# A change to a kernel

A Trainium2 kernel in Tile. Each change is traced through the code before it is run; then its result is given, and at the end why.

## The inputs

From the reference program:

~~~python
kernel_name = 'mk_prb_d1_jaxref_r4_55c6e7'
~~~

The reference program's inputs, by name, type and shape:

~~~text
L0_attn_hidden_states: float32 [4, 2048, 256]
L0_attn_Wq: float32 [256, 256]
L0_attn_Wk: float32 [256, 256]
L0_attn_Wv: float32 [256, 256]
L0_attn_conv_q: float32 [256, 4]
L0_attn_conv_k: float32 [256, 4]
L0_attn_conv_v: float32 [256, 4]
L0_attn_W_init: float32 [1, 16, 16, 16]
L0_attn_ln_gamma: float32 [16]
L0_attn_ln_beta: float32 [16]
L0_attn_Wg: float32 [256, 256]
L0_attn_Wo: float32 [256, 256]
L0_ffn_Wr: float32 [256, 16]
L0_ffn_br: float32 [16]
L0_ffn_W1: float32 [16, 256, 256]
L0_ffn_b1: float32 [16, 256]
L0_ffn_g1: float32 [16, 256]
L0_ffn_be1: float32 [16, 256]
L0_ffn_W2: float32 [16, 256, 256]
L0_ffn_b2: float32 [16, 256]
~~~

## The kernel

This version passes the check below.

~~~python
from contextlib import ExitStack
import concourse.bass as bass
import concourse.tile as tile
from concourse import mybir
from concourse.masks import make_identity
from concourse._compat import with_exitstack
FP = mybir.dt.float32
I32 = mybir.dt.int32
AF = mybir.ActivationFunctionType
ALU = mybir.AluOpType
AX = mybir.AxisListType
PSUM = bass.MemoryType.PSUM
DRAM = bass.MemoryType.DRAM
PE = mybir.EngineType.PE
DVE = mybir.EngineType.DVE
P = 128
LN_EPS = 1e-5
L2_EPS = 1e-12
@with_exitstack
def titans_moe_kernel(
    ctx: ExitStack,
    tc: tile.TileContext,
    x, Wq, Wk, Wv, conv_q, conv_k, conv_v, W_init, ln_gamma, ln_beta, Wg, Wo,
    Wr, br, W1, b1, g1, be1, W2, b2,
    out,
):
    nc = tc.nc
    B, L, D = x.shape
    N = B * L
    H = W_init.shape[1]
    DK = W_init.shape[2]
    E = Wr.shape[1]
    KS = conv_q.shape[1]
    HALO = KS - 1
    BLK = 512
    NB = N // BLK
    BPB = L // BLK
    NC = BLK // P
    NTT = N // P
    HH = H // 2
    NS = (2 * N + E * (P - 1)) // P
    xf = x.rearrange("b l d -> (b l) d")
    of = out.rearrange("b l d -> (b l) d")
    const = ctx.enter_context(tc.tile_pool(name="const", bufs=1))
    keep = ctx.enter_context(tc.tile_pool(name="keep", bufs=1))
    dram = ctx.enter_context(tc.tile_pool(name="dram", bufs=1, space=DRAM))
    xn_d = dram.tile([N, D], FP, name="xn_d")
    slot_d = dram.tile([P * NS, 1], I32, name="slot_d")
    ys_d = dram.tile([P * NS, D], FP, name="ys_d")
    ident = const.tile([P, P], FP, name="ident")
    make_identity(nc, ident)
    nhalf = const.tile([P, P], FP, name="nhalf")
    nc.gpsimd.memset(nhalf, -0.5)
    blk = [keep.tile([P, 2 * BLK], FP, name=f"blk{i}") for i in range(NB)]
    xnT = [t.rearrange("p (a t) -> p a t", a=2) for t in blk]
    res = [t.rearrange("p (c d) -> p c d", c=NC) for t in blk]
    tok = const.tile([P, NTT], I32, name="tok")
    nc.gpsimd.iota(tok, pattern=[[P, NTT]], base=0, channel_multiplier=1)
    addr_i = const.tile([P, 2, NTT], I32, name="addr_i")
    pos_i = const.tile([P, 2, NTT], I32, name="pos_i")
    wts = const.tile([P, 2, NTT], FP, name="wts")
    et_i = const.tile([1, NS], I32, name="et_i")
    g1T = const.tile([P, E, 4], FP, name="g1T")
    with ExitStack() as ph:
        rp = ph.enter_context(tc.tile_pool(name="rt", bufs=1))
        logit = rp.tile([P, NTT, E], FP, name="logit")
        with ExitStack() as ph1:
            lp = ph1.enter_context(tc.tile_pool(name="ln", bufs=3))
            ptr = ph1.enter_context(tc.tile_pool(name="ptr", bufs=4, space=PSUM))
            plg = ph1.enter_context(tc.tile_pool(name="plg", bufs=2, space=PSUM))
            wr = rp.tile([P, 2, E], FP, name="wr")
            nc.scalar.dma_start(out=wr, in_=Wr.rearrange("(a p) e -> p a e", p=P))
            brb = rp.tile([P, E], FP, name="brb")
            nc.scalar.dma_start(out=brb, in_=br.partition_broadcast(P))
            zero_i = rp.tile([P, NS], I32, name="zero_i")
            nc.gpsimd.memset(zero_i, 0)
            nc.scalar.dma_start(
                out=slot_d.rearrange("(p s) o -> p (s o)", p=P), in_=zero_i
            )
            for i in range(NB):
                rows = bass.ts(i, BLK)
                xt = lp.tile([P, NC, D], FP, name="xt")
                nc.sync.dma_start(
                    out=xt, in_=xf[rows, :].rearrange("(c p) d -> p c d", p=P)
                )
                st = lp.tile([P, NC, 6], FP, name="st")
                mv = lp.tile([P, NC, 2], FP, name="mv")
                for c in range(NC):
                    nc.vector.bn_stats(st[:, c, :], xt[:, c, :])
                    nc.vector.bn_aggr(mv[:, c, :], st[:, c, :])
                ve = lp.tile([P, NC], FP, name="ve")
                nc.vector.tensor_scalar(ve, mv[:, :, 1], LN_EPS, None, ALU.add)
                rs = lp.tile([P, NC], FP, name="rs")
                nc.gpsimd.tensor_tensor(rs, ve, nhalf[:, :NC], ALU.pow)
                xn = lp.tile([P, NC, D], FP, name="xn")
                for c in range(NC):
                    nc.vector.tensor_scalar(
                        xn[:, c, :], xt[:, c, :], mv[:, c, 0:1], rs[:, c : c + 1],
                        ALU.subtract, ALU.mult,
                    )
                nc.sync.dma_start(
                    out=xn_d[rows, :].rearrange("(c p) d -> p c d", p=P), in_=xn
                )
                for a in range(2):
                    pt = ptr.tile([P, BLK], FP, name="pt")
                    for c in range(NC):
                        nc.tensor.transpose(
                            pt[:, bass.ts(c, P)], xn[:, c, bass.ts(a, P)], ident
                        )
                    nc.scalar.copy(xnT[i][:, a, :], pt)
                pl = plg.tile([P, NC, E], FP, name="pl")
                for c in range(NC):
                    for a in range(2):
                        nc.tensor.matmul(
                            pl[:, c, :], xnT[i][:, a, bass.ts(c, P)], wr[:, a, :],
                            start=(a == 0), stop=(a == 1),
                        )
                nc.vector.tensor_tensor(
                    logit[:, bass.ts(i, NC), :], pl,
                    brb.unsqueeze(1).to_broadcast([P, NC, E]), ALU.add,
                )
        with ExitStack() as ph2:
            qp = ph2.enter_context(tc.tile_pool(name="rs", bufs=1))
            prt = ph2.enter_context(tc.tile_pool(name="prt", bufs=1, space=PSUM))
            def big(name):
                return qp.tile([P, NTT, E], FP, name=name)
            def small(name):
                return qp.tile([P, NTT], FP, name=name)
            def over_e(t):
                return t.unsqueeze(2).to_broadcast([P, NTT, E])
            iom = qp.tile([P, E], FP, name="iom")
            nc.gpsimd.iota(
                iom, pattern=[[1, E]], base=-E, channel_multiplier=0,
                allow_small_or_imprecise_dtypes=True,
            )
            iomb = iom.unsqueeze(1).to_broadcast([P, NTT, E])
            def first_max(src, name):
                m = small(f"m{name}")
                nc.vector.tensor_reduce(m, src, AX.X, ALU.max)
                t = big("t")
                nc.vector.tensor_tensor(t, src, over_e(m), ALU.is_equal)
                nc.vector.tensor_tensor(t, t, iomb, ALU.mult)
                ix = small(f"ix{name}")
                nc.vector.tensor_reduce(ix, t, AX.X, ALU.min)
                oh = big(f"oh{name}")
                nc.vector.tensor_tensor(oh, iomb, over_e(ix), ALU.is_equal)
                return m, oh
            m1, oh1 = first_max(logit, "1")
            l2 = big("l2")
            nc.vector.scalar_tensor_tensor(l2, oh1, -3.0e38, logit, ALU.mult, ALU.add)
            m2, oh2 = first_max(l2, "2")
            ex = big("t")
            nc.vector.tensor_tensor(ex, logit, over_e(m1), ALU.subtract)
            nc.scalar.activation(ex, ex, AF.Exp)
            e2 = small("e2")
            nc.vector.tensor_tensor(e2, m2, m1, ALU.subtract)
            nc.scalar.activation(e2, e2, AF.Exp)
            sm = small("sm")
            nc.vector.tensor_reduce(sm, ex, AX.X, ALU.add)
            p1 = small("p1")
            nc.vector.reciprocal(p1, sm)
            p2 = small("p2")
            nc.vector.tensor_tensor(p2, e2, p1, ALU.mult)
            den = small("den")
            nc.vector.tensor_tensor(den, p1, p2, ALU.add)
            nc.vector.tensor_scalar(den, den, 1e-9, None, ALU.max)
            rden = small("rden")
            nc.vector.reciprocal(rden, den)
            nc.vector.tensor_tensor(wts[:, 0, :], p1, rden, ALU.mult)
            nc.vector.tensor_tensor(wts[:, 1, :], p2, rden, ALU.mult)
            msk = big("l2")
            nc.vector.tensor_tensor(msk, oh1, oh2, ALU.add)
            ones = qp.tile([P, P], FP, name="ones")
            nc.gpsimd.memset(ones, 1.0)
            tri = qp.tile([P, P], FP, name="tri")
            nc.gpsimd.affine_select(
                out=tri, in_=ones, pattern=[[1, P]], compare_op=ALU.is_gt,
                fill=0.0, base=0, channel_multiplier=-1,
            )
            ppre = prt.tile([P, NTT, E], FP, name="ppre")
            ptot = prt.tile([P, NTT, E], FP, name="ptot")
            hb = NTT // 2
            for w, dst in ((tri, ppre), (ones, ptot)):
                for j in range(2):
                    nc.tensor.matmul(
                        dst[:, bass.ts(j, hb), :], w, msk[:, bass.ts(j, hb), :],
                        start=True, stop=True,
                    )
            tot = big("tot")
            nc.scalar.copy(tot, ptot)
            def scan(src, n, mk):
                cur, s, r = src, 1, 0
                while s < n:
                    nxt = mk(r)
                    nc.vector.tensor_copy(nxt[:, 0:s], cur[:, 0:s])
                    nc.vector.tensor_tensor(
                        nxt[:, s:n], cur[:, s:n], cur[:, 0 : n - s], ALU.add
                    )
                    cur, s, r = nxt, 2 * s, r + 1
                return cur
            inc = scan(tot, NTT, lambda r: big(("sa", "sb")[r % 2]))
            pos = big("pos")
            nc.vector.tensor_tensor(pos, inc, tot, ALU.subtract)
            nc.vector.tensor_tensor(pos, pos, ppre, ALU.add)
            cnt = qp.tile([P, E], FP, name="cnt")
            nc.vector.tensor_copy(cnt, inc[:, NTT - 1, :])
            io64 = qp.tile([P, NTT], FP, name="io64")
            nc.gpsimd.iota(
                io64, pattern=[[P, NTT]], base=0, channel_multiplier=0,
                allow_small_or_imprecise_dtypes=True,
            )
            cmpt = qp.tile([P, E, NTT], FP, name="cmpt")
            nc.vector.tensor_tensor(
                cmpt, cnt.unsqueeze(2).to_broadcast([P, E, NTT]),
                io64.unsqueeze(1).to_broadcast([P, E, NTT]), ALU.is_gt,
            )
            nt = qp.tile([P, E], FP, name="nt")
            nc.vector.tensor_reduce(nt, cmpt, AX.X, ALU.add)
            tend = scan(nt, E, lambda r: qp.tile([P, E], FP, name=f"te{r}"))
            base = qp.tile([P, E], FP, name="base")
            nc.vector.tensor_tensor(base, tend, nt, ALU.subtract)
            nc.vector.tensor_scalar(base, base, float(P), None, ALU.mult)
            nc.vector.tensor_tensor(
                pos, pos, base.unsqueeze(1).to_broadcast([P, NTT, E]), ALU.add
            )
            posf = qp.tile([P, 2, NTT], FP, name="posf")
            for k, oh in enumerate((oh1, oh2)):
                t = big("t")
                nc.vector.tensor_tensor(t, pos, oh, ALU.mult)
                nc.vector.tensor_reduce(posf[:, k, :], t, AX.X, ALU.add)
            nc.vector.tensor_copy(pos_i, posf)
            lo = qp.tile([P, 2, NTT], I32, name="lo")
            nc.vector.tensor_scalar(lo, pos_i, P - 1, None, ALU.bitwise_and)
            hi = qp.tile([P, 2, NTT], I32, name="hi")
            nc.vector.tensor_scalar(hi, pos_i, 7, None, ALU.logical_shift_right)
            nc.vector.scalar_tensor_tensor(
                addr_i, lo, float(NS), hi, ALU.mult, ALU.add
            )
            ios = qp.tile([1, NS], FP, name="ios")
            nc.gpsimd.iota(
                ios, pattern=[[1, NS]], base=0, channel_multiplier=0,
                allow_small_or_imprecise_dtypes=True,
            )
            le = qp.tile([1, NS, E], FP, name="le")
            nc.vector.tensor_tensor(
                le, ios.unsqueeze(2).to_broadcast([1, NS, E]),
                tend[0:1, :].unsqueeze(1).to_broadcast([1, NS, E]), ALU.is_ge,
            )
            et = qp.tile([1, NS], FP, name="et")
            nc.vector.tensor_reduce(et, le, AX.X, ALU.add)
            nc.vector.tensor_scalar(et_i, et, float(E - 1), None, ALU.min)
    with ExitStack() as ph:
        ac = ph.enter_context(tc.tile_pool(name="ac", bufs=1))
        bp = ph.enter_context(tc.tile_pool(name="bp", bufs=2))
        cp = ph.enter_context(tc.tile_pool(name="cp", bufs=2))
        pmm = ph.enter_context(tc.tile_pool(name="pmm", bufs=3, space=PSUM))
        psc = ph.enter_context(tc.tile_pool(name="psc", bufs=1, space=PSUM))
        po = ph.enter_context(tc.tile_pool(name="po", bufs=1, space=PSUM))
        wT = {}
        for n, w in (("k", Wk), ("q", Wq), ("v", Wv), ("g", Wg), ("o", Wo)):
            wl = bp.tile([P, 2, D], FP, name="wl")
            nc.scalar.dma_start(out=wl, in_=w.rearrange("(o p) i -> p o i", p=P))
            pw = pmm.tile([P, BLK], FP, name="mm")
            for a in range(2):
                for o in range(2):
                    nc.tensor.transpose(
                        pw[:, a * D + o * P : a * D + (o + 1) * P],
                        wl[:, o, bass.ts(a, P)], ident,
                    )
            wT[n] = ac.tile([P, 2, D], FP, name=f"w{n}T")
            nc.scalar.copy(wT[n].rearrange("p a o -> p (a o)"), pw)
        cw = {}
        for n, w in (("q", conv_q), ("k", conv_k), ("v", conv_v)):
            cw[n] = ac.tile([P, 2, KS], FP, name=f"c{n}")
            nc.scalar.dma_start(out=cw[n], in_=w.rearrange("(a p) j -> p a j", p=P))
            nc.vector.tensor_scalar(
                cw[n][:, :, KS - 1], cw[n][:, :, KS - 1], 1.0, None, ALU.add
            )
        gb = ac.tile([P, 2], FP, name="gb")
        for j, w in enumerate((ln_gamma, ln_beta)):
            for h in range(HH):
                nc.scalar.dma_start(
                    out=gb[bass.ts(h, DK), j : j + 1], in_=w.rearrange("(d o) -> d o", o=1)
                )
        bd = ac.tile([P, P], FP, name="bd")
        nc.gpsimd.memset(bd, 1.0)
        bd3 = bd.rearrange("p (h d) -> p h d", d=DK)
        nc.gpsimd.affine_select(
            out=bd3, in_=bd3, pattern=[[-DK, HH], [0, DK]], compare_op=ALU.is_ge,
            fill=0.0, base=0, channel_multiplier=1,
        )
        nc.gpsimd.affine_select(
            out=bd3, in_=bd3, pattern=[[DK, HH], [0, DK]], compare_op=ALU.is_ge,
            fill=0.0, base=DK - 1, channel_multiplier=-1,
        )
        hm = ac.tile([P, HH], FP, name="hm")
        nc.vector.tensor_copy(hm, bd3[:, :, 0])
        par = ac.tile([P, 2], FP, name="par")
        hm2 = hm.rearrange("p (r j) -> p j r", j=2)
        nc.vector.tensor_reduce(par, hm2, AX.X, ALU.add)
        cz = ac.tile([P, P], FP, name="cz")
        nc.gpsimd.memset(cz, 1.0)
        nc.gpsimd.affine_select(
            out=cz, in_=cz, pattern=[[1, P]], compare_op=ALU.is_ge,
            fill=0.0, base=0, channel_multiplier=-1,
        )
        czb = cz.unsqueeze(1).to_broadcast([P, 4, P])
        bdb = bd.unsqueeze(1).to_broadcast([P, 2, P])
        s0 = ac.tile([P, 2, P], FP, name="s0")
        nc.gpsimd.memset(s0, 0.0)
        for h in range(H):
            r = (h % HH) * DK
            nc.scalar.dma_start(
                out=s0[r : r + DK, h // HH, r : r + DK], in_=W_init[0, h]
            )
        A = {}
        raw_prev = {}
        def project(i, n):
            a_ = A.setdefault(i, {})
            first = i % BPB == 0
            if n == "g":
                gT = bp.tile([P, 2, BLK], FP, name="gT")
                a_["g"] = gT
            else:
                raw = bp.tile([P, 2, HALO + BLK], FP, name="raw", bufs=4)
                if first:
                    nc.gpsimd.memset(raw[:, :, 0:HALO], 0.0)
                else:
                    nc.gpsimd.tensor_copy(
                        raw[:, :, 0:HALO], raw_prev[n][:, :, BLK : BLK + HALO]
                    )
                raw_prev[n] = raw
                zT = bp.tile([P, 2, BLK], FP, name=f"{n}T")
                a_[n] = zT
                if n == "q":
                    qm = bp.tile([P, 2, 2, BLK], FP, name="qm")
                    a_["qm"] = qm
            for o in range(2):
                pp = pmm.tile([P, BLK], FP, name="mm")
                for a in range(2):
                    nc.tensor.matmul(
                        pp, wT[n][:, a, bass.ts(o, P)], xnT[i][:, a, :],
                        start=(a == 0), stop=(a == 1),
                    )
                if n == "g":
                    nc.scalar.copy(gT[:, o, :], pp)
                    continue
                nc.scalar.copy(raw[:, o, HALO:], pp)
                acc = bp.tile([P, BLK], FP, name="acc")
                nc.scalar.activation(
                    acc, pp, AF.Copy, scale=cw[n][:, o, KS - 1 : KS]
                )
                for j in range(KS - 1):
                    nc.vector.scalar_tensor_tensor(
                        acc, raw[:, o, j : j + BLK], cw[n][:, o, j : j + 1], acc,
                        ALU.mult, ALU.add,
                    )
                nc.scalar.activation(zT[:, o, :], acc, AF.Silu)
                if n == "q":
                    for j in range(2):
                        nc.scalar.activation(
                            qm[:, o, j, :], acc, AF.Silu, scale=par[:, j : j + 1]
                        )
        def norms(i):
            a_ = A[i]
            pn = pmm.tile([P, NC, 2, H], FP, name="mm")
            for z, n in enumerate("qk"):
                sq = bp.tile([P, 2, BLK], FP, name="sq")
                for o in range(2):
                    nc.scalar.activation(sq[:, o, :], a_[n][:, o, :], AF.Square)
                    for c in range(NC):
                        nc.tensor.matmul(
                            pn[:, c, z, bass.ts(o, HH)], sq[:, o, bass.ts(c, P)], hm,
                            start=True, stop=True,
                        )
            ss = bp.tile([P, NC, 2, H], FP, name="ss")
            nc.vector.tensor_scalar(ss, pn, L2_EPS, None, ALU.add)
            rn = bp.tile([P, NC, 2, H], FP, name="rn")
            nc.gpsimd.tensor_tensor(
                rn.rearrange("p c z h -> p (c z h)"),
                ss.rearrange("p c z h -> p (c z h)"),
                nhalf[:, : NC * 2 * H], ALU.pow,
            )
            a_["rn"] = rn
        G = {}
        def heads(t):
            return t.rearrange("p (h d) -> p h d", d=DK)
        def over_d(t):
            return t.unsqueeze(2).to_broadcast([P, H, DK])
        def scores(g):
            i, c = divmod(g, NC)
            a_, cols = A[i], bass.ts(g % NC, P)
            pt = pmm.tile([P, BLK], FP, name="mm")
            for z, n in enumerate("kv"):
                for o in range(2):
                    nc.tensor.transpose(
                        pt[:, z * D + o * P : z * D + (o + 1) * P],
                        a_[n][:, o, cols], ident,
                    )
            kt = cp.tile([P, D], FP, name="kt")
            nc.scalar.copy(kt, pt[:, 0:D])
            vt = cp.tile([P, D], FP, name="vt")
            nc.vector.tensor_tensor(
                heads(vt), heads(pt[:, D : 2 * D]), over_d(a_["rn"][:, c, 1, :]),
                ALU.mult,
            )
            ps = [psc.tile([P, 2, 2, P], FP, name=f"sc{r}") for r in range(4)]
            for o in range(2):
                for r in range(4):
                    rows = bass.ts(r, 32)
                    nc.tensor.matmul(
                        ps[r][:, o], a_["k"][rows, o, cols], a_["qm"][rows, o, :, cols],
                        start=True, stop=True,
                    )
            sm = []
            for r in range(4):
                s = cp.tile([P, 2, 2, P], FP, name=f"sm{r}")
                nc.vector.tensor_tensor(
                    s.rearrange("p o j q -> p (o j) q"),
                    ps[r].rearrange("p o j q -> p (o j) q"), czb, ALU.mult,
                )
                sm.append(s)
            G[g] = {"kt": kt, "vt": vt, "sm": sm}
        state = {}
        def mix(g):
            i, c = divmod(g, NC)
            a_, cols, d_ = A[i], bass.ts(c, P), G[g]
            in_seq = g % (BPB * NC)
            s = s0 if in_seq == 0 else state["s"]
            pso = po.tile([P, D], FP, name="pso")
            for o in range(2):
                nc.tensor.matmul(
                    pso[:, bass.ts(o, P)], a_["q"][:, o, cols], s[:, o, :],
                    start=True, stop=False,
                )
                for h in range(HH):
                    hc = bass.ts(o * HH + h, DK)
                    nc.tensor.matmul(
                        pso[:, hc], d_["sm"][h // 2][:, o, h % 2, :], d_["vt"][:, hc],
                        start=False, stop=(h == HH - 1),
                    )
            if in_seq < BPB * NC - 1:
                pu = pmm.tile([P, 2, P], FP, name="mm")
                for o in range(2):
                    nc.tensor.matmul(
                        pu[:, o, :], d_["kt"][:, bass.ts(o, P)], d_["vt"][:, bass.ts(o, P)],
                        start=True, stop=True,
                    )
                up = cp.tile([P, 2, P], FP, name="up")
                nc.vector.tensor_tensor(up, pu, bdb, ALU.mult)
                s2 = cp.tile([P, 2, P], FP, name="s")
                nc.gpsimd.tensor_tensor(s2, s, up, ALU.add)
                state["s"] = s2
            ot = cp.tile([P, D], FP, name="ot")
            nc.vector.tensor_tensor(
                heads(ot), heads(pso), over_d(a_["rn"][:, c, 0, :]), ALU.mult
            )
            su = cp.tile([P, H], FP, name="su")
            nc.vector.tensor_reduce(su, heads(ot), AX.X, ALU.add)
            oc = cp.tile([P, D], FP, name="oc")
            nc.vector.scalar_tensor_tensor(
                heads(oc), over_d(su), -1.0 / DK, heads(ot), ALU.mult, ALU.add
            )
            sq = cp.tile([P, D], FP, name="osq")
            nc.scalar.activation(sq, oc, AF.Square)
            va = cp.tile([P, H], FP, name="va")
            nc.vector.tensor_reduce(va, heads(sq), AX.X, ALU.add)
            nc.vector.tensor_scalar(va, va, 1.0 / DK, LN_EPS, ALU.mult, ALU.add)
            rs = cp.tile([P, H], FP, name="ors")
            nc.gpsimd.tensor_tensor(rs, va, nhalf[:, :H], ALU.pow)
            on = cp.tile([P, D], FP, name="on")
            nc.vector.tensor_tensor(heads(on), heads(oc), over_d(rs), ALU.mult)
            d_["on"] = on
        def project_out(g):
            i, c = divmod(g, NC)
            a_, cols, d_ = A[i], bass.ts(c, P), G.pop(g)
            pt = pmm.tile([P, 2, P], FP, name="mm")
            for o in range(2):
                nc.tensor.transpose(pt[:, o, :], d_["on"][:, bass.ts(o, P)], ident)
            oT = cp.tile([P, 2, P], FP, name="oT")
            nc.scalar.activation(
                oT, pt, AF.Identity, bias=gb[:, 1:2], scale=gb[:, 0:1]
            )
            og = cp.tile([P, 2, P], FP, name="og")
            nc.vector.tensor_tensor(og, oT, a_["g"][:, :, cols], ALU.mult)
            py = pmm.tile([P, D], FP, name="mm")
            for o in range(2):
                nc.tensor.matmul(
                    py, og[:, o, :], wT["o"][:, o, :], start=(o == 0), stop=(o == 1)
                )
            nc.vector.tensor_tensor(res[i][:, c, :], py, a_["x"][:, c, :], ALU.add)
            if c == NC - 1:
                del A[i]
        def stage(i, part):
            if part == 0:
                project(i, "k")
            elif part == 1:
                project(i, "q")
                norms(i)
            elif part == 2:
                project(i, "v")
            else:
                project(i, "g")
                xr = bp.tile([P, NC, D], FP, name="xr")
                nc.sync.dma_start(
                    out=xr,
                    in_=xf[bass.ts(i, BLK), :].rearrange("(c p) d -> p c d", p=P),
                )
                A[i]["x"] = xr
        for part in range(4):
            stage(0, part)
        for g in range(NTT + 2):
            if g < NTT:
                scores(g)
                for k in range(2):
                    nc.gpsimd.indirect_dma_start(
                        out=slot_d[:, :],
                        out_offset=bass.IndirectOffsetOnAxis(
                            ap=addr_i[:, k, g : g + 1], axis=0
                        ),
                        in_=tok[:, g : g + 1],
                        in_offset=None,
                    )
            if 1 <= g <= NTT:
                mix(g - 1)
            if g >= 2:
                project_out(g - 2)
            if g // NC + 1 < NB:
                stage(g // NC + 1, g % NC)
    with ExitStack() as ph:
        wp = ph.enter_context(tc.tile_pool(name="wp", bufs=1))
        mp = ph.enter_context(tc.tile_pool(name="mp", bufs=3))
        px = ph.enter_context(tc.tile_pool(name="px", bufs=2, space=PSUM))
        phh = ph.enter_context(tc.tile_pool(name="phh", bufs=2, space=PSUM))
        w1 = wp.tile([P, E, 2 * D], FP, name="w1")
        w2 = wp.tile([P, E, 2 * D], FP, name="w2")
        eg = E // 4
        for t, w in ((w1, W1), (w2, W2)):
            for j in range(4):
                es = bass.ts(j, eg)
                eng = nc.sync if j % 2 == 0 else nc.scalar
                eng.dma_start(
                    out=t[:, es, :].rearrange("p e (a o) -> p e a o", a=2),
                    in_=w[es].rearrange("e (a p) o -> p e a o", p=P),
                )
        b1b = wp.tile([P, E, D], FP, name="b1b")
        nc.sync.dma_start(
            out=b1b.rearrange("p e o -> p (e o)"),
            in_=b1.rearrange("e o -> (e o)").partition_broadcast(P),
        )
        b2b = wp.tile([P, E, D], FP, name="b2b")
        nc.scalar.dma_start(
            out=b2b.rearrange("p e o -> p (e o)"),
            in_=b2.rearrange("e o -> (e o)").partition_broadcast(P),
        )
        gl = wp.tile([E, 2, D], FP, name="gl")
        nc.sync.dma_start(out=gl[:, 0, :], in_=g1)
        nc.sync.dma_start(out=gl[:, 1, :], in_=be1)
        pg = px.tile([P, 4, E], FP, name="xT")
        for j in range(2):
            for a in range(2):
                nc.tensor.transpose(
                    pg[:, 2 * j + a, :], gl[:, j, bass.ts(a, P)], ident[:E, :E]
                )
        nc.vector.tensor_copy(g1T.rearrange("p e j -> p j e"), pg)
        slots = wp.tile([P, NS], I32, name="slots")
        nc.sync.dma_start(out=slots, in_=slot_d.rearrange("(p s) o -> p (s o)", p=P))
        M = {}
        def up(t):
            e_pe, e_v = (
                nc.values_load(
                    et_i[0:1, t : t + 1], engines=(eng,), min_val=0, max_val=E - 1,
                    skip_runtime_bounds_check_because="clamped to the experts",
                )
                for eng in (PE, DVE)
            )
            xg = mp.tile([P, D], FP, name="xg", bufs=4)
            nc.gpsimd.indirect_dma_start(
                out=xg[:, :],
                out_offset=None,
                in_=xn_d[:, :],
                in_offset=bass.IndirectOffsetOnAxis(ap=slots[:, t : t + 1], axis=0),
            )
            pt = px.tile([P, 2, P], FP, name="xT")
            for a in range(2):
                nc.tensor.transpose(pt[:, a, :], xg[:, bass.ts(a, P)], ident)
            xT = mp.tile([P, 2, P], FP, name="xTs")
            nc.scalar.copy(xT, pt)
            pu = phh.tile([P, D], FP, name="pu")
            for a in range(2):
                nc.tensor.matmul(
                    pu, xT[:, a, :],
                    w1[:, bass.ds(e_pe, 1), bass.ts(a, D)].rearrange("p e o -> p (e o)"),
                    start=(a == 0), stop=(a == 1),
                )
            hs = mp.tile([P, D], FP, name="hs")
            nc.vector.tensor_tensor(
                hs, pu, b1b[:, bass.ds(e_v, 1), :].rearrange("p e o -> p (e o)"), ALU.add
            )
            st = mp.tile([P, 6], FP, name="hst")
            nc.vector.bn_stats(st, hs)
            mv = mp.tile([P, 2], FP, name="hmv")
            nc.vector.bn_aggr(mv, st)
            ve = mp.tile([P, 1], FP, name="hve")
            nc.vector.tensor_scalar(ve, mv[:, 1:2], LN_EPS, None, ALU.add)
            rs = mp.tile([P, 1], FP, name="hrs")
            nc.gpsimd.tensor_tensor(rs, ve, nhalf[:, 0:1], ALU.pow)
            gt = mp.tile([P, 4], FP, name="gt")
            nc.vector.tensor_copy(
                gt, g1T[:, bass.ds(e_v, 1), :].rearrange("p e j -> p (e j)")
            )
            M[t] = {"hs": hs, "mv": mv, "rs": rs, "gt": gt, "e_pe": e_pe, "e_v": e_v}
        def down(t):
            d_ = M.pop(t)
            hn = mp.tile([P, D], FP, name="hn")
            nc.vector.tensor_scalar(
                hn, d_["hs"], d_["mv"][:, 0:1], d_["rs"], ALU.subtract, ALU.mult
            )
            pt = px.tile([P, 2, P], FP, name="hT")
            for a in range(2):
                nc.tensor.transpose(pt[:, a, :], hn[:, bass.ts(a, P)], ident)
            hT = mp.tile([P, 2, P], FP, name="hTs")
            for a in range(2):
                nc.scalar.activation(
                    hT[:, a, :], pt[:, a, :], AF.Gelu,
                    bias=d_["gt"][:, 2 + a : 3 + a], scale=d_["gt"][:, a : a + 1],
                )
            pd = phh.tile([P, D], FP, name="pd")
            for a in range(2):
                nc.tensor.matmul(
                    pd, hT[:, a, :],
                    w2[:, bass.ds(d_["e_pe"], 1), bass.ts(a, D)].rearrange(
                        "p e o -> p (e o)"
                    ),
                    start=(a == 0), stop=(a == 1),
                )
            ys = mp.tile([P, D], FP, name="ys")
            nc.vector.tensor_tensor(
                ys, pd, b2b[:, bass.ds(d_["e_v"], 1), :].rearrange("p e o -> p (e o)"),
                ALU.add,
            )
            nc.sync.dma_start(out=ys_d[bass.ts(t, P), :], in_=ys)
        for t in range(NS + 1):
            if t < NS:
                up(t)
            if t >= 1:
                down(t - 1)
        for g in range(NTT):
            i, c = divmod(g, NC)
            yk = []
            for k in range(2):
                y = mp.tile([P, D], FP, name=f"y{k}", bufs=4)
                nc.gpsimd.indirect_dma_start(
                    out=y[:, :],
                    out_offset=None,
                    in_=ys_d[:, :],
                    in_offset=bass.IndirectOffsetOnAxis(
                        ap=pos_i[:, k, g : g + 1], axis=0
                    ),
                )
                yk.append(y)
            acc = res[i][:, c, :]
            for k in range(2):
                nc.vector.scalar_tensor_tensor(
                    acc, yk[k], wts[:, k, g : g + 1], acc, ALU.mult, ALU.add
                )
            nc.sync.dma_start(out=of[bass.ts(g, P), :], in_=acc)
_INS = [
    "L0_attn_hidden_states", "L0_attn_Wq", "L0_attn_Wk", "L0_attn_Wv",
    "L0_attn_conv_q", "L0_attn_conv_k", "L0_attn_conv_v", "L0_attn_W_init",
    "L0_attn_ln_gamma", "L0_attn_ln_beta", "L0_attn_Wg", "L0_attn_Wo",
    "L0_ffn_Wr", "L0_ffn_br", "L0_ffn_W1", "L0_ffn_b1", "L0_ffn_g1",
    "L0_ffn_be1", "L0_ffn_W2", "L0_ffn_b2",
]
_OUTS = [((4, 2048, 256), "float32")]
def kernel(**inputs):
    import numpy as _np
    import concourse.bacc as _bacc
    import concourse.tile as _tile
    from concourse import mybir as _mybir
    from concourse.bass_utils import run_bass_kernel_spmd as _run
    nc = _bacc.Bacc("TRN2", target_bir_lowering=False, num_devices=1)
    arrays, args = {}, []
    for name in _INS:
        a = _np.ascontiguousarray(inputs[name])
        arrays[f"in_{name}_dram"] = a
        args.append(nc.dram_tensor(f"in_{name}_dram", a.shape, _mybir.dt.from_np(a.dtype), kind="ExternalInput").ap())
    for i, (shape, dtype) in enumerate(_OUTS):
        dt = _mybir.dt.from_np(_np.dtype(dtype))
        args.append(nc.dram_tensor(f"out_{i}_dram", shape, dt, kind="ExternalOutput").ap())
    with _tile.TileContext(nc) as tc:
        titans_moe_kernel(tc, *args)
    r = _run(nc, [arrays], core_ids=[0])
    got = tuple(r.results[0][f"out_{i}_dram"] for i in range(len(_OUTS)))
    return got[0]
~~~

## The check

Each version is built for the chip and then run in the instruction-level simulator with its race detector on. The run must end, and the outputs must be finite and agree with the reference within bounds. A version can fail by a data race, a semaphore race, a deadlock, NaN or inf, wrong values, a read of memory that it has not written, or a refusal by the build. The simulator fills memory that was never written with NaN and refuses most reads of bytes that still belong to an earlier tile. Tile gives a tile its slot at its first write; tiles of one tag take their slots in the order in which the code first writes them, while other ready work may be reordered; a deadlock over slots is found when the kernel is built.

## Change 1, to the kernel above

~~~diff
--- before.py
+++ after.py
@@ -253,12 +253,13 @@
         ac = ph.enter_context(tc.tile_pool(name="ac", bufs=1))
         bp = ph.enter_context(tc.tile_pool(name="bp", bufs=2))
         cp = ph.enter_context(tc.tile_pool(name="cp", bufs=2))
-        pmm = ph.enter_context(tc.tile_pool(name="pmm", bufs=3, space=PSUM))
+        pmm = ph.enter_context(tc.tile_pool(name="pmm", bufs=2, space=PSUM))
         psc = ph.enter_context(tc.tile_pool(name="psc", bufs=1, space=PSUM))
         po = ph.enter_context(tc.tile_pool(name="po", bufs=1, space=PSUM))
+        psm = ph.enter_context(tc.tile_pool(name="psm", bufs=1, space=PSUM))
         wT = {}
         for n, w in (("k", Wk), ("q", Wq), ("v", Wv), ("g", Wg), ("o", Wo)):
-            wl = bp.tile([P, 2, D], FP, name="wl")
+            wl = bp.tile([P, 2, D], FP, name="wl", tag="acc")
             nc.scalar.dma_start(out=wl, in_=w.rearrange("(o p) i -> p o i", p=P))
             pw = pmm.tile([P, BLK], FP, name="mm")
             for a in range(2):
@@ -298,6 +299,27 @@
         par = ac.tile([P, 2], FP, name="par")
         hm2 = hm.rearrange("p (r j) -> p j r", j=2)
         nc.vector.tensor_reduce(par, hm2, AX.X, ALU.add)
+        cen = ac.tile([P, P], FP, name="cen")
+        nc.vector.scalar_tensor_tensor(cen, bd, -1.0 / DK, ident, ALU.mult, ALU.add)
+        hv = ac.tile([P, 2, 2, 32], FP, name="hv")
+        nc.gpsimd.memset(hv, 0.0)
+        for o in range(2):
+            for z, f in enumerate((1.0 / DK, LN_EPS)):
+                nc.vector.tensor_scalar(
+                    hv[:, z, o, bass.ts(o, HH)], hm, f, None, ALU.mult
+                )
+        ex = ac.tile([P, NC, 2, P], FP, name="ex")
+        exf = ex.rearrange("p c o q -> p (c o q)")
+        nc.gpsimd.memset(exf, 1.0)
+        ex3 = exf.rearrange("p (c h d) -> p c h d", c=NC, d=DK)
+        nc.gpsimd.affine_select(
+            out=ex3, in_=ex3, pattern=[[-32, NC], [-1, H], [0, DK]],
+            compare_op=ALU.is_equal, fill=0.0, base=0, channel_multiplier=1,
+        )
+        tiny = ac.tile([P, 1], FP, name="tiny")
+        nc.gpsimd.memset(tiny, LN_EPS * L2_EPS)
+        tiny2 = ac.tile([P, 1], FP, name="tiny2")
+        nc.gpsimd.memset(tiny2, L2_EPS)
         cz = ac.tile([P, P], FP, name="cz")
         nc.gpsimd.memset(cz, 1.0)
         nc.gpsimd.affine_select(
@@ -313,8 +335,19 @@
             nc.scalar.dma_start(
                 out=s0[r : r + DK, h // HH, r : r + DK], in_=W_init[0, h]
             )
+        s0m = ac.tile([P, 2], FP, name="s0m")
+        nc.vector.tensor_reduce(s0m, s0, AX.X, ALU.add)
+        nc.vector.tensor_scalar(s0m, s0m, -1.0 / DK, None, ALU.mult)
+        for o in range(2):
+            nc.vector.scalar_tensor_tensor(
+                s0[:, o, :], bd, s0m[:, o : o + 1], s0[:, o, :], ALU.mult, ALU.add
+            )
+        NVZ = 3
+        vzs = [ac.tile([P, H * 32], FP, name=f"vz{r}") for r in range(NVZ)]
+        for t in vzs:
+            nc.gpsimd.memset(t, 0.0)
         A = {}
-        raw_prev = {}
+        halo = {n: ac.tile([P, 2, HALO], FP, name=f"halo_{n}") for n in "kqv"}
         def project(i, n):
             a_ = A.setdefault(i, {})
             first = i % BPB == 0
@@ -322,14 +355,11 @@
                 gT = bp.tile([P, 2, BLK], FP, name="gT")
                 a_["g"] = gT
             else:
-                raw = bp.tile([P, 2, HALO + BLK], FP, name="raw", bufs=4)
+                raw = bp.tile([P, 2, HALO + BLK], FP, name="raw")
                 if first:
                     nc.gpsimd.memset(raw[:, :, 0:HALO], 0.0)
                 else:
-                    nc.gpsimd.tensor_copy(
-                        raw[:, :, 0:HALO], raw_prev[n][:, :, BLK : BLK + HALO]
-                    )
-                raw_prev[n] = raw
+                    nc.gpsimd.tensor_copy(raw[:, :, 0:HALO], halo[n])
                 zT = bp.tile([P, 2, BLK], FP, name=f"{n}T")
                 a_[n] = zT
                 if n == "q":
@@ -356,52 +386,59 @@
                         ALU.mult, ALU.add,
                     )
                 nc.scalar.activation(zT[:, o, :], acc, AF.Silu)
+                if o == 1 and i % BPB < BPB - 1:
+                    nc.gpsimd.tensor_copy(halo[n], raw[:, :, BLK : BLK + HALO])
                 if n == "q":
                     for j in range(2):
                         nc.scalar.activation(
                             qm[:, o, j, :], acc, AF.Silu, scale=par[:, j : j + 1]
                         )
+        def squares(i, n):
+            sq = bp.tile([P, 2, BLK], FP, name=f"sq{n}", bufs=2 if n == "q" else 1)
+            for o in range(2):
+                nc.scalar.activation(sq[:, o, :], A[i][n][:, o, :], AF.Square)
+            return sq
         def norms(i):
             a_ = A[i]
-            pn = pmm.tile([P, NC, 2, H], FP, name="mm")
-            for z, n in enumerate("qk"):
-                sq = bp.tile([P, 2, BLK], FP, name="sq")
-                for o in range(2):
-                    nc.scalar.activation(sq[:, o, :], a_[n][:, o, :], AF.Square)
-                    for c in range(NC):
-                        nc.tensor.matmul(
-                            pn[:, c, z, bass.ts(o, HH)], sq[:, o, bass.ts(c, P)], hm,
-                            start=True, stop=True,
-                        )
-            ss = bp.tile([P, NC, 2, H], FP, name="ss")
-            nc.vector.tensor_scalar(ss, pn, L2_EPS, None, ALU.add)
-            rn = bp.tile([P, NC, 2, H], FP, name="rn")
-            nc.gpsimd.tensor_tensor(
-                rn.rearrange("p c z h -> p (c z h)"),
-                ss.rearrange("p c z h -> p (c z h)"),
-                nhalf[:, : NC * 2 * H], ALU.pow,
-            )
+            a_["sq"] = squares(i, "q")
+            sq = squares(i, "k")
+            pn = psm.tile([P, NC, H], FP, name="sm")
+            for o in range(2):
+                for c in range(NC):
+                    nc.tensor.matmul(
+                        pn[:, c, bass.ts(o, HH)], sq[:, o, bass.ts(c, P)], hm,
+                        start=True, stop=True,
+                    )
+            ss = bp.tile([P, NC, H], FP, name="ss")
+            nc.scalar.activation(ss, pn, AF.Sqrt, bias=tiny2)
+            rn = bp.tile([P, NC, H], FP, name="rn")
+            nc.vector.reciprocal(rn, ss)
             a_["rn"] = rn
         G = {}
         def heads(t):
             return t.rearrange("p (h d) -> p h d", d=DK)
         def over_d(t):
             return t.unsqueeze(2).to_broadcast([P, H, DK])
+        def values(t):
+            return t.rearrange("p (a s d) -> p a s d", s=4, d=DK)[:, :, 0:4:3, :]
         def scores(g):
             i, c = divmod(g, NC)
             a_, cols = A[i], bass.ts(g % NC, P)
             pt = pmm.tile([P, BLK], FP, name="mm")
-            for z, n in enumerate("kv"):
-                for o in range(2):
-                    nc.tensor.transpose(
-                        pt[:, z * D + o * P : z * D + (o + 1) * P],
-                        a_[n][:, o, cols], ident,
-                    )
+            for o in range(2):
+                nc.tensor.transpose(pt[:, bass.ts(o, P)], a_["k"][:, o, cols], ident)
+            for o in range(2):
+                nc.tensor.matmul(
+                    pt[:, D + o * P : D + (o + 1) * P], a_["v"][:, o, cols], cen,
+                    start=True, stop=True,
+                )
             kt = cp.tile([P, D], FP, name="kt")
             nc.scalar.copy(kt, pt[:, 0:D])
-            vt = cp.tile([P, D], FP, name="vt")
+            vz = vzs[g % NVZ]
             nc.vector.tensor_tensor(
-                heads(vt), heads(pt[:, D : 2 * D]), over_d(a_["rn"][:, c, 1, :]),
+                values(vz),
+                pt[:, D : 2 * D].rearrange("p (a s d) -> p a s d", s=2, d=DK),
+                over_d(a_["rn"][:, c, :]).rearrange("p (a s) d -> p a s d", s=2),
                 ALU.mult,
             )
             ps = [psc.tile([P, 2, 2, P], FP, name=f"sc{r}") for r in range(4)]
@@ -420,75 +457,92 @@
                     ps[r].rearrange("p o j q -> p (o j) q"), czb, ALU.mult,
                 )
                 sm.append(s)
-            G[g] = {"kt": kt, "vt": vt, "sm": sm}
+            G[g] = {"kt": kt, "vz": vz, "sm": sm}
         state = {}
         def mix(g):
             i, c = divmod(g, NC)
-            a_, cols, d_ = A[i], bass.ts(c, P), G[g]
+            a_, cols, d_ = A[i], bass.ts(c, P), G.pop(g)
             in_seq = g % (BPB * NC)
             s = s0 if in_seq == 0 else state["s"]
-            pso = po.tile([P, D], FP, name="pso")
+            vz = d_["vz"]
+            if c % 2 == 0:
+                pso = po.tile([P, 2, 2, P], FP, name="pso")
+                a_["pso"] = pso
+            pso = a_["pso"]
             for o in range(2):
                 nc.tensor.matmul(
-                    pso[:, bass.ts(o, P)], a_["q"][:, o, cols], s[:, o, :],
-                    start=True, stop=False,
-                )
-                for h in range(HH):
-                    hc = bass.ts(o * HH + h, DK)
-                    nc.tensor.matmul(
-                        pso[:, hc], d_["sm"][h // 2][:, o, h % 2, :], d_["vt"][:, hc],
-                        start=False, stop=(h == HH - 1),
-                    )
+                    pso[:, o, c % 2, :], s[:, o, :], a_["q"][:, o, cols],
+                    start=True, stop=False, skip_group_check=True,
+                )
+                for j in range(2):
+                    for r in range(4):
+                        h = o * HH + 2 * r + j
+                        nc.tensor.matmul(
+                            pso[bass.ts(r, 32), o, c % 2, :], vz[:, bass.ts(h, 32)],
+                            d_["sm"][r][:, o, j, :],
+                            start=False, stop=(j == 1), skip_group_check=True,
+                        )
             if in_seq < BPB * NC - 1:
-                pu = pmm.tile([P, 2, P], FP, name="mm")
+                pu = psm.tile([P, 2, P], FP, name="sm")
                 for o in range(2):
                     nc.tensor.matmul(
-                        pu[:, o, :], d_["kt"][:, bass.ts(o, P)], d_["vt"][:, bass.ts(o, P)],
-                        start=True, stop=True,
+                        pu[:, o, :], d_["kt"][:, bass.ts(o, P)],
+                        values(vz)[:, bass.ts(o, 4)], start=True, stop=True,
                     )
                 up = cp.tile([P, 2, P], FP, name="up")
                 nc.vector.tensor_tensor(up, pu, bdb, ALU.mult)
                 s2 = cp.tile([P, 2, P], FP, name="s")
                 nc.gpsimd.tensor_tensor(s2, s, up, ALU.add)
                 state["s"] = s2
-            ot = cp.tile([P, D], FP, name="ot")
-            nc.vector.tensor_tensor(
-                heads(ot), heads(pso), over_d(a_["rn"][:, c, 0, :]), ALU.mult
-            )
-            su = cp.tile([P, H], FP, name="su")
-            nc.vector.tensor_reduce(su, heads(ot), AX.X, ALU.add)
-            oc = cp.tile([P, D], FP, name="oc")
-            nc.vector.scalar_tensor_tensor(
-                heads(oc), over_d(su), -1.0 / DK, heads(ot), ALU.mult, ALU.add
-            )
-            sq = cp.tile([P, D], FP, name="osq")
-            nc.scalar.activation(sq, oc, AF.Square)
-            va = cp.tile([P, H], FP, name="va")
-            nc.vector.tensor_reduce(va, heads(sq), AX.X, ALU.add)
-            nc.vector.tensor_scalar(va, va, 1.0 / DK, LN_EPS, ALU.mult, ALU.add)
-            rs = cp.tile([P, H], FP, name="ors")
-            nc.gpsimd.tensor_tensor(rs, va, nhalf[:, :H], ALU.pow)
-            on = cp.tile([P, D], FP, name="on")
-            nc.vector.tensor_tensor(heads(on), heads(oc), over_d(rs), ALU.mult)
-            d_["on"] = on
+            if c == 0:
+                oc = bp.tile([P, 2, BLK], FP, name="oc", bufs=1)
+                osq = bp.tile([P, 2, BLK], FP, name="osq", bufs=1)
+                a_["oc"], a_["osq"] = oc, osq
+            if c % 2 == 1:
+                to = slice((c - 1) * P, (c + 1) * P)
+                src = pso.rearrange("p o c q -> p o (c q)")
+                nc.scalar.copy(a_["oc"][:, :, to], src)
+                nc.scalar.activation(a_["osq"][:, :, to], src, AF.Square)
+        def norm_out(i):
+            a_ = A[i]
+            pv = psm.tile([P, P], FP, name="sm")
+            for z, t in enumerate((a_["osq"], a_["sq"])):
+                for o in range(2):
+                    for c in range(NC):
+                        nc.tensor.matmul(
+                            pv[bass.ts(c, 32), :], hv[:, z, o, :], t[:, o, bass.ts(c, P)],
+                            start=(z == 0 and o == 0), stop=(z == 1 and o == 1),
+                            skip_group_check=True,
+                        )
+            sd = bp.tile([P, P], FP, name="sd")
+            nc.scalar.activation(sd, pv, AF.Sqrt, bias=tiny)
+            rs = bp.tile([P, P], FP, name="ors")
+            nc.vector.reciprocal(rs, sd)
+            og = bp.tile([P, 2, BLK], FP, name="og", bufs=1)
+            for o in range(2):
+                pb = pmm.tile([P, BLK], FP, name="mm")
+                for c in range(NC):
+                    nc.tensor.matmul(
+                        pb[:, bass.ts(c, P)], ex[:, c, o, :], rs, start=True, stop=True
+                    )
+                on = bp.tile([P, BLK], FP, name="on")
+                nc.vector.tensor_tensor(on, a_["oc"][:, o, :], pb, ALU.mult)
+                nc.scalar.activation(
+                    on, on, AF.Identity, bias=gb[:, 1:2], scale=gb[:, 0:1]
+                )
+                nc.gpsimd.tensor_tensor(og[:, o, :], on, a_["g"][:, o, :], ALU.mult)
+            a_["og"] = og
         def project_out(g):
             i, c = divmod(g, NC)
-            a_, cols, d_ = A[i], bass.ts(c, P), G.pop(g)
-            pt = pmm.tile([P, 2, P], FP, name="mm")
-            for o in range(2):
-                nc.tensor.transpose(pt[:, o, :], d_["on"][:, bass.ts(o, P)], ident)
-            oT = cp.tile([P, 2, P], FP, name="oT")
-            nc.scalar.activation(
-                oT, pt, AF.Identity, bias=gb[:, 1:2], scale=gb[:, 0:1]
-            )
-            og = cp.tile([P, 2, P], FP, name="og")
-            nc.vector.tensor_tensor(og, oT, a_["g"][:, :, cols], ALU.mult)
+            a_, cols = A[i], bass.ts(c, P)
+            xr = cp.tile([P, D], FP, name="xr")
+            nc.sync.dma_start(out=xr, in_=xf[bass.ts(g, P), :])
             py = pmm.tile([P, D], FP, name="mm")
             for o in range(2):
                 nc.tensor.matmul(
-                    py, og[:, o, :], wT["o"][:, o, :], start=(o == 0), stop=(o == 1)
-                )
-            nc.vector.tensor_tensor(res[i][:, c, :], py, a_["x"][:, c, :], ALU.add)
+                    py, a_["og"][:, o, cols], wT["o"][:, o, :], start=(o == 0), stop=(o == 1)
+                )
+            nc.vector.tensor_tensor(res[i][:, c, :], py, xr, ALU.add)
             if c == NC - 1:
                 del A[i]
         def stage(i, part):
@@ -501,12 +555,6 @@
                 project(i, "v")
             else:
                 project(i, "g")
-                xr = bp.tile([P, NC, D], FP, name="xr")
-                nc.sync.dma_start(
-                    out=xr,
-                    in_=xf[bass.ts(i, BLK), :].rearrange("(c p) d -> p c d", p=P),
-                )
-                A[i]["x"] = xr
         for part in range(4):
             stage(0, part)
         for g in range(NTT + 2):
@@ -523,8 +571,10 @@
                     )
             if 1 <= g <= NTT:
                 mix(g - 1)
-            if g >= 2:
-                project_out(g - 2)
+            if g >= NC and g % NC == 0:
+                norm_out(g // NC - 1)
+                for c in range(NC):
+                    project_out(g - NC + c)
             if g // NC + 1 < NB:
                 stage(g // NC + 1, g % NC)
     with ExitStack() as ph:
~~~

### Trace

1. Diff, hunk by hunk.
   - PSUM pools: `pmm` goes from 3 to 2 buffers, and `psm` (1 buffer) is added.
   - `wl` takes tag `acc`.
   - New constants in `ac`: `cen`, `hv`, `ex`, `tiny`, `tiny2`.
   - `s0` is centred in place through `s0m`. Three zeroed `vz` tiles are added.
   - `raw` drops from 4 buffers to 2, and `halo` tiles replace `raw_prev`.
   - `norms`: only k is normalised; q's squares are kept. Sqrt plus reciprocal replaces pow.
   - `scores`: v goes through `cen` into padded `vz`.
   - `mix`: the output is transposed into `pso` [P,2,2,P].
   - `norm_out` is new and runs once per block. `project_out` loads its own `xr`.
   - The loop calls `norm_out` and four `project_out` at every fourth g.

2. Sizes. x is [4,2048,256], so N=8192, NB=16, BPB=4, NC=4, NTT=64. Four 32-row score groups with two heads each give HH=8, H=16, DK=16. `conv` is taken as KS=4 and E as 16.

3. PSUM banks: `pmm` 2, `psc` 4 (512 fp32 each), `po` 1 (2·2·128 = 512 fp32, exactly one bank), `psm` 1. The total is 8 and fits.

4. SBUF is close to the limit, so it is added in bytes per partition.
   - const 3648; keep 16·4096 = 65536.
   - ac: 10240 for the weights, 96 cw, 32 gb, 512 bd, 64 hm/par, 512 cen, 512 hv, 4096 ex, 64 tiny, 512 cz, 1024 s0, 32 s0m, 6144 vz, 96 halo = 23936.
   - bp: acc 4096, gT 8192, raw 8256, k/q/v 24576, qm 16384, sqq 8192, sqk 4096, ss/rn 1024, oc/osq 8192, sd/ors 2048, og 4096, on 4096 = 93248.
   - cp: kt 2048, sm 16384, up/s/xr 6144 = 24576.
   - The sum is 210944. The limit is about 208 KiB, so about 1,900 bytes remain. The old version sums to 211200 the same way, so the demand falls by 256.

5. Does `vz` put each head on the right rows? `values(vz)` views 512 columns as [8,4,16] and keeps s=0 and s=3. Head 2a sits at 64a..64a+15 and head 2a+1 at 64a+48..64a+63. The slice `vz[:, bass.ts(h, 32)]` is thus [data, 0] for an even head and [0, data] for an odd one. With `h = o * HH + 2 * r + j` the output rows are 32r+16j, which is feature 16·(h mod 8). The zeros come from the memsets of `vzs`, and no later write touches s=1 or s=2.

6. Written bits in `pso`. The first matmul per (o, c%2) has `start=True` with M=128, clearing bits for the bank over four quadrants. The column halves already finished keep their data; the Trainium skill's PSUM page says `first_mm` clears bits, not data. The 32-row matmuls then add in their own quadrant, where the first matmul set the bits of those columns. All use K=128, so no two row tiles meet in a bank; different column tiles may share one.

7. `pv`: each chunk c writes quadrant c, with start at z=0,o=0. Could the start of c=1 clear c=0's bits? The zero region is bank by the quadrants written, so no. `hv` has 32 columns with 16 zero, so all 128 rows of `pv` are written. Padding rows hold 0 + 1e-17; sqrt gives about 3e-9 and the reciprocal about 3e8. That is finite, and `ex` multiplies it by 0.

8. Arithmetic. `cen` = I − bd/16 centres v over a head. `s0m` is the row sum over −16, and `bd * s0m + s0` centres the state; each row of `s0` is nonzero only in its block. Hence the output is centred. With the q scale r, r·y/sqrt(r²·var+eps) equals y/sqrt(var + eps·(Σq²+1e-12)). `hv` supplies 1/16 and LN_EPS, and `tiny` supplies eps·1e-12. The k scale is carried in `vz`, which serves both the scores and the update. The algebra agrees.

9. `ex3` keeps p = 32c + h. Column h·16+d of chunk c is o·128+q with h = 8o+q//16, so `ex[:, c, o, :]` broadcasts row 32c+h of `rs` to that head's features. `gb` is per feature partition, matching the transposed `on`. `og` is [features, tokens], right as the stationary operand against `wT["o"]`.

10. Halo. `halo[n]` takes raw columns 512..514 after o=1, the last three real columns. At i=0 and i=4 the memset serves instead. At i=1 the read precedes that block's own write; i=3 writes none, and i=4 reads none. The g branch leaves by `continue` before the new line.

11. Slots over time.
   - g=0 runs scores(0) and stage(1,0). g=1 runs mix(0). g=2 runs mix(1), which first writes `oc` and `osq`.
   - g=4 runs scores(4), mix(3), norm_out(0), project_out 0..3, then stage(2,0). The next `oc` write comes at mix(5), g=6, after norm_out(0). One buffer suffices.
   - qT of block 2 is written at g=5, after block 0's last read at g=4. gT of block 2 comes at g=7.
   - `pso` is reused at c=2 after the scalar copies of c=1. `sm` in `psm` serves pn, pu and pv, each drained before the next in program order.
   - g=64 runs mix(63), norm_out(15) and project_out(60..63); g=65 does nothing. `A[i]` is deleted only after that. No slot waits on a later tile.

12. Reuse of `vzs[g % 3]`: scores(3) overwrites the tile of g=0 at iteration 3; mix(0) read it at iteration 1. It is one tile throughout, so Tile's tracking orders the write after those reads.

13. Operand legality. The `vz` write has three free dims (64, 48, 1), with one PSUM input. The update matmul's moving operand is [P,4,2,16] against an output [P,128]: 128 elements both sides, though the shapes differ. Whether the builder insists on equal shapes cannot be told from the printed lines. GpSimd ops (`halo`, `og`, s2, memsets) touch SBUF only. `skip_group_check` is a builder argument whose acceptance is likewise unseen.

14. `wl` under tag `acc`: both are 2048 bytes, and five weight tiles are written and drained before the first `acc`. `res[i]` overwrites `xnT[i]` from g=4i+4 on, after the last projection of block i at g=4i−1.

15. Weighing: no step gives a wrong order, an unwritten read or an overflow. The riskiest access is the quadrant accumulation onto `pso`, closed by the full-height `start=True` matmul that precedes it. What remains is builder acceptance of the differing shape in `pu` and the narrow space margin, which still fits. The forecast is that the version passes.

Verdict before the run: it passes the check (chance of passing: 82 in 100).

### Result

The version passed the check. It also gave the right result on a Trainium2 chip.

## Why change 1 passed

A near version deadlocked:

~~~text
DeadlockException: Deadlock detected!
Tile hv_1101 (needed by I-1197, InstTensorCopy from kernel.py::390) is waiting for a slot of tag 'hv' (without tag= or offset=, a tile's tag is its name) of pool 'ac' (bufs=1); all of that tag's slots are held by hv_1054.
Tile sm0_1808 (needed by I-1809, InstTensorTensor from kernel.py::455) is waiting for a slot of tag 'sm0' (without tag= or offset=, a tile's tag is its name) of pool 'cp' (bufs=2); all of that tag's slots are held by sm0_1549, sm0_1698.
[cut]
~~~

From that version to this one:

~~~diff
--- before.py
+++ after.py
@@ -348,5 +348,5 @@
             nc.gpsimd.memset(t, 0.0)
         A = {}
-        halo = {n: ac.tile([P, 2, HALO], FP, name=f"h{n}") for n in "kqv"}
+        halo = {n: ac.tile([P, 2, HALO], FP, name=f"halo_{n}") for n in "kqv"}
         def project(i, n):
             a_ = A.setdefault(i, {})
~~~

The easiest place to break is the tag namespace of pool `ac`, which has `bufs=1`. The change adds a long-lived constant there, `hv = ac.tile([P, 2, 2, 32], FP, name="hv")`. It also adds three carry tiles, built over `"kqv"`. A tile without `tag=` or `offset=` takes its name as its tag: the message says this.

In the near version `name=f"h{n}"` gave the v carry the name `hv` as well. One slot then had to serve both. The message shows `hv_1101`, needed by an `InstTensorCopy`, waiting while `hv_1054` holds the slot. Likely `hv_1101` is the carry, first written by `nc.gpsimd.tensor_copy(halo[n], raw[:, :, BLK : BLK + HALO])`, and `hv_1054` is the constant.

The constant is still read by `norm_out`, up to the last block. For the later blocks that work depends on the carry, which `project` copies into the next block's `raw`, so the slot cannot be released first. The wait of `sm0_1808` is likely a consequence downstream.

`name=f"halo_{n}"` gives three tags that no other `ac` tile has, so each tile keeps its own slot through all blocks. The `pso` accumulation holds separately: a full-height `start=True` matmul precedes the quadrant adds, as the PSUM page requires.

The trace in hindsight. Step 11 carried the slot verdict, and its live ranges recount correctly. It ended "No slot waits on a later tile", which is true here, but it never compared tag names within `ac`. Step 10 followed the halo data without its name, so the line that the near version turned on went unexamined.

Step 7 is false in "`hv` has 32 columns with 16 zero": each `hv[:, z, o, :]` used has 8 filled and 24 zero; 16 are zero only across both values of o.

The space total of 210944 and the old 211200 recount. Step 2 took KS and E, and steps 4 and 10 use them. The result settles step 13's doubts: the differing shape in `pu` and `skip_group_check` were accepted.

To carry over. When a change adds long-lived tiles to a `bufs=1` pool, expand every generated name and compare it with the pool's other names, since a tile without `tag=` or `offset=` shares slots by name. A match between two tiles whose lives overlap can deadlock the build.
